# A change to a kernel

A Trainium2 kernel in Tile. Each change is traced through the code before it is run; then its result is given, and at the end why.

## The inputs

From the reference program:

~~~python
kernel_name = 'mk_hybrid_d1_jaxref_r4_695f6b'
~~~

The reference program's inputs, by name, type and shape:

~~~text
L0_attn_a_x: float32 [8, 512, 256]
L0_attn_a_Wp1: float32 [256, 256]
L0_attn_a_bp1: float32 [256]
L0_attn_a_Wp2: float32 [256, 256]
L0_attn_a_bp2: float32 [256]
L0_attn_a_conv_w: float32 [256, 256]
L0_attn_a_conv_b: float32 [256]
L0_attn_a_Wa: float32 [256, 256]
L0_attn_a_ba: float32 [256]
L0_attn_a_Wx: float32 [256, 256]
L0_attn_a_bx: float32 [256]
L0_attn_a_Lam: float32 [256]
L0_attn_a_Wp3: float32 [256, 256]
L0_attn_a_bp3: float32 [256]
L0_attn_b_x_re: float32 [512]
L0_attn_b_x_im: float32 [512]
L0_attn_b_nu_log: float32 [512]
L0_attn_b_theta_log: float32 [512]
L0_attn_b_gamma_log: float32 [512]
L0_attn_b_B_re: float32 [512, 256]
L0_attn_b_B_im: float32 [512, 256]
L0_attn_b_C_re: float32 [256, 512]
L0_attn_b_C_im: float32 [256, 512]
L0_attn_b_D: float32 [256, 256]
L0_ffn_qweights: int32 [6, 256, 256]
L0_ffn_scales: float32 [6, 256, 16]
L0_ffn_biases: float32 [6, 256]
L0_ffn_lora_a: float32 [6, 32, 256]
L0_ffn_lora_b: float32 [6, 256, 32]
L0_ffn_ln_gamma: float32 [3, 256]
L0_ffn_ln_beta: float32 [3, 256]
~~~

## The kernel

This version passes the check below. Lines that stand in the diff are not repeated here, as marked.

~~~python
# ... lines 1 to 3 stand in the diff
import concourse.tile as tile
from concourse import mybir
from concourse._compat import with_exitstack
from concourse.masks import make_identity
F32 = mybir.dt.float32
F32R = mybir.dt.float32r
I32 = mybir.dt.int32
AF = mybir.ActivationFunctionType
ALU = mybir.AluOpType
PSUM = bass.MemoryType.PSUM
P = 128
D = 256
NCH = 8
# ... lines 17 to 22 stand in the diff
        "x_re", "x_im", "theta", "nu", "gam"]
VW = [2] * 19 + [4] * 5
VOFF = dict(zip(VECS, np.cumsum([0] + VW[:-1]).tolist()))
VN = sum(VW)
INV_2PI = 0x28be60db9391054a7f09d5f47d4d377036d8a5664f10e4107f9458eaf7aef158
# ... lines 28 to 72 stand in the diff
    def col(name, j, n=1):
# ... lines 74 to 102 stand in the diff
        wtiles(name)
        split(WH[name], WL[name], src, eng_h, eng_l)
    def weight_half(name, k, src):
        if name not in WH:
            wtiles(name)
        A.activation(WH[name][:, k, :], src, AF.Copy)
        V.tensor_tensor(WL[name][:, k, :], src, WH[name][:, k, :], ALU.subtract)
# ... lines 110 to 118 stand in the diff
    V.memset(ones_f, 1.0 / D)
    eps_t = ctile([P, 1], F32, "eps")
    V.memset(eps_t, EPS)
    CE = [1.9875691500E-4, 1.3981999507E-3, 8.3334519073E-3, 4.1665795894E-2, 1.6666665459E-1, 5.0000001201E-1]
# ... lines 123 to 135 stand in the diff
        V.tensor_tensor(g, r, v, ALU.is_gt)
        eng.tensor_tensor(o, r, g, ALU.subtract)
        return o
    def pow2(k, n, eng):
        t = sm(n, I32)
        eng.tensor_scalar(t, k, 127.0, 8388608.0, ALU.add, ALU.mult)
        return t.bitcast(F32)
    def exp_cols(src, n, eng):
        x = sm(n)
        eng.tensor_scalar(x, src, -87.0, 88.0, ALU.max, ALU.min)
        v = sm(n)
        eng.tensor_scalar(v, x, LOG2E, 0.5, ALU.mult, ALU.add)
        k = sfloor(v, n, eng)
        r = sm(n)
        V.scalar_tensor_tensor(r, k, -LN2A, x, ALU.mult, ALU.add)
        r2 = sm(n)
        V.scalar_tensor_tensor(r2, k, -LN2B, r, ALU.mult, ALU.add)
        z = sm(n)
        eng.tensor_tensor(z, r2, r2, ALU.mult)
        y = sm(n)
        eng.tensor_scalar(y, r2, CE[0], CE[1], ALU.mult, ALU.add)
        for c in CE[2:]:
            t = sm(n)
            eng.tensor_tensor(t, y, r2, ALU.mult)
            y = sm(n)
            eng.tensor_scalar(y, t, c, 1.0, ALU.add, ALU.mult)
        t = sm(n)
        eng.tensor_tensor(t, y, z, ALU.mult)
        u = sm(n)
        eng.tensor_tensor(u, t, r2, ALU.add)
        p = pow2(k, n, eng)
        o = sm(n)
        V.scalar_tensor_tensor(o, u, 1.0, p, ALU.add, ALU.mult)
        return o
    def exp_cols_fma(src, n, eng):
        def fma(a, b, c):
            o = sm(n)
            for j in range(n):
                A.activation(o[:, j:j + 1], a[:, j:j + 1], AF.Identity,
                             scale=b[:, j:j + 1] if not isinstance(b, float) else b,
                             bias=c[:, j:j + 1])
            return o
        def cst(v):
            t = sm(n)
            eng.memset(t, v)
            return t
        x = sm(n)
        eng.tensor_scalar(x, src, -87.0, 88.0, ALU.max, ALU.min)
        v = fma(x, LOG2E, cst(0.5))
        k = sfloor(v, n, eng)
        r = fma(k, -LN2A, x)
        r = fma(k, -LN2B, r)
        z = sm(n)
        eng.tensor_tensor(z, r, r, ALU.mult)
        y = cst(CE[0])
        for c in CE[1:]:
            y = fma(y, r, cst(c))
        y = fma(y, z, r)
        p = pow2(k, n, eng)
        o = sm(n)
        V.scalar_tensor_tensor(o, y, 1.0, p, ALU.add, ALU.mult)
        return o
    lamv = col("Lam", 0, 2)
    nl = sm(2)
    V.tensor_scalar(nl, lamv, -1.0, 1.0, ALU.mult, ALU.mult)
    na = sm(2)
    V.tensor_tensor(na, nl, lamv, ALU.min)
    ex = exp_cols(na, 2, V)
    den = sm(2)
    V.tensor_scalar(den, ex, 2.0, 1.0, ALU.add, ALU.mult)
    rden = sm(2)
    V.reciprocal(rden, den)
    sq_ = sm(2)
    V.tensor_tensor(sq_, ex, rden, ALU.mult)
    s2 = sm(2)
    V.tensor_tensor(s2, sq_, sq_, ALU.mult)
    acc = sm(2)
    V.memset(acc, 1.0 / 17)
    for d in (15, 13, 11, 9, 7, 5, 3, 1):
        t = sm(2)
        V.tensor_tensor(t, acc, s2, ALU.mult)
        acc = sm(2)
        V.tensor_scalar(acc, t, 1.0 / d, 1.0, ALU.add, ALU.mult)
    lp = sm(2)
    V.scalar_tensor_tensor(lp, acc, 2.0, sq_, ALU.mult, ALU.mult)
    sp = sm(2)
    V.scalar_tensor_tensor(sp, nl, 0.0, lp, ALU.max, ALU.add)
    kk = ctile([P, 2], F32, "kk")
    V.tensor_scalar(kk, sp, -4.0, 1.0, ALU.mult, ALU.mult)
    hba = ctile([P, 4], F32, "hba")
    V.tensor_scalar(hba, col("ba", 0, 4), 0.5, 1.0, ALU.mult, ALU.mult)
# ... lines 227 to 235 stand in the diff
        ps = vbank()
        for h in range(2):
            T.matmul(ps[:, :D], wp2[:, h, mt * P:(mt + 1) * P], cwt[:, h, :], start=h == 0, stop=h == 1)
        weight_half("p2c", mt, ps[:, :D])
        ps = vbank()
        for h in range(2):
            T.matmul(ps[:, :1], cwt[:, h, mt * P:(mt + 1) * P], col("bp2", h), start=h == 0, stop=h == 1)
        V.tensor_tensor(bc[:, mt:mt + 1], ps[:, :1], col("conv_b", mt), ALU.add)
    weight("a", load_w(w_a[2]))
    weight("x", load_w(w_a[3]))
    w3 = load_w(w_a[4])
    w3h = stile()
# ... lines 248 to 331 stand in the diff
    def ffn_weight(l):
        q = load_w(q_t[l], dt=I32)
        scb = load_w(sc[l])
        lab = load_w(la[l], (32, 2, D))
        lat, lbt = lab[:, 0, :], lab[:, 1, :]
        w = stile()
        V.tensor_scalar(w, q, -7.5, 1.0 / 7.5, ALU.add, ALU.mult)
        V.tensor_tensor(w, w, scb, ALU.mult)
        for k in range(2):
            ps = vbank()
            T.matmul(ps[:, :D], lat[:, k * P:(k + 1) * P], lbt, start=True, stop=True)
            V.tensor_tensor(w[:, k, :], w[:, k, :], ps[:, :D], ALU.add)
        if l % 2 == 0:
            m = sm(2)
            V.tensor_reduce(m, w, axis=mybir.AxisListType.X, op=ALU.add)
            V.tensor_scalar(m, m, 1.0 / D, 1.0, ALU.mult, ALU.mult)
            for k in range(2):
                V.tensor_scalar(w[:, k, :], w[:, k, :], m[:, k:k + 1], 1.0, ALU.subtract, ALU.mult)
            ps = vbank()
            for k in range(2):
                T.matmul(ps[:, :1], ones_f, col(f"b{l}", k), start=k == 0, stop=k == 1)
            for k in range(2):
                V.tensor_tensor(cbias[:, l + k:l + k + 1], col(f"b{l}", k), ps[:, :1], ALU.subtract)
        weight(f"f{l}", w)
    def mean_of(s_tile):
        ps = vbank()
# ... lines 358 to 436 stand in the diff
        gam = exp_cols(col("gam", 0, 4), 4, G)
        g2, g2n = sm(4), sm(4)
        G.tensor_scalar(g2, gam, 2.0, 1.0, ALU.mult, ALU.mult)
        G.tensor_scalar(g2n, gam, -2.0, 1.0, ALU.mult, ALU.mult)
        th = exp_cols_fma(col("theta", 0, 4), 4, G)
        r = th
        parts = []
        for e in range(120, -12, -12):
            d_, dm = sm(4), sm(4)
            G.tensor_scalar(dm, r, 2.0 ** -e, MAGIC, ALU.mult, ALU.add)
            G.tensor_scalar(d_, dm, -MAGIC, 1.0, ALU.add, ALU.mult)
            r2 = sm(4)
            V.scalar_tensor_tensor(r2, d_, -(2.0 ** e), r, ALU.mult, ALU.add)
            parts.append((e, d_))
            r = r2
        tot = sm(4)
        G.tensor_scalar(tot, r, 1.0 / (2.0 * np.pi), 1.0, ALU.mult, ALU.mult)
        def frac(v):
            t, o = sm(4), sm(4)
            G.tensor_scalar(t, v, MAGIC, -MAGIC, ALU.add, ALU.add)
            G.tensor_tensor(o, v, t, ALU.subtract)
            return o
        for e, d_ in parts:
            pa, pb, pc = turn_parts(e)
            for p_ in (pc, pb):
                t = sm(4)
                V.scalar_tensor_tensor(t, d_, p_, tot, ALU.mult, ALU.add)
                tot = t
            a_ = sm(4)
            G.tensor_scalar(a_, d_, pa, 1.0, ALU.mult, ALU.mult)
            t = sm(4)
# ... lines 468 to 474 stand in the diff
        V.scalar_tensor_tensor(cs, sh_, -2.0, sh_, ALU.mult, ALU.mult)
        lre, lim = sm(4), sm(4)
        V.scalar_tensor_tensor(lre, cs, 1.0, mod, ALU.add, ALU.mult)
        G.tensor_tensor(lim, sn, mod, ALU.mult)
        xr, xi = col("x_re", 0, 4), col("x_im", 0, 4)
        def mul(a, b):
            t = sm(4)
            G.tensor_tensor(t, a, b, ALU.mult)
            return t
        cre, cim = sm(4), sm(4)
        G.tensor_tensor(cre, mul(lre, xr), mul(lim, xi), ALU.subtract)
        G.tensor_tensor(cim, mul(lre, xi), mul(lim, xr), ALU.add)
# ... lines 487 to 494 stand in the diff
        for i, cc, gg in ((0, cre2, g2), (1, cim2, g2n)):
            for j in range(2):
                bn, ct = load_w(b_nat[i][:, 2 * j:2 * j + 2]), load_w(bc_t[i][:, 2 * j:2 * j + 2])
                for h in range(2):
                    for jb in range(2):
                        T.matmul(acc_c[jb][:, :1], ct[:, h, jb * P:(jb + 1) * P], cc[:, 2 * j + h:2 * j + h + 1], start=n == 0, stop=n == 7)
                    G.tensor_scalar(ct[:, h, :], ct[:, h, :], gg[:, 2 * j + h:2 * j + h + 1], 1.0, ALU.mult, ALU.mult)
                    for ib in range(2):
                        T.matmul(acc_m[ib][:, :D], bn[:, h, ib * P:(ib + 1) * P], ct[:, h, :], start=n == 0, stop=n == 7)
                    n += 1
        for jb in range(2):
            V.tensor_copy(cb[:, jb:jb + 1], acc_c[jb][:, :1])
        for ib in range(2):
            V.tensor_tensor(dt_[:, ib, :], dt_[:, ib, :], acc_m[ib][:, :D], ALU.add)
        weight("m", dt_)
    def exp_neg(v):
# ... lines 511 to 547 stand in the diff
    a = {k: np.asarray(v) for k, v in inputs.items()}
    def get(block, name):
        return a[f"L0_{block}_{name}"]
    def rows(w):
        return w.reshape(-1, P, w.shape[-1]).transpose(1, 0, 2)
    def cols(v):
        return v.reshape(-1, P).T
    x = get("attn_a", "x")
    bias, gamma, beta = get("ffn", "biases"), get("ffn", "ln_gamma"), get("ffn", "ln_beta")
    parts = {n: get("attn_a", n) for n in ("bp1", "bp2", "conv_b", "ba", "bx", "Lam", "bp3")}
    parts.update({f"b{i}": bias[i] for i in range(6)})
    parts.update({f"g{i}": gamma[i] for i in range(3)})
    parts.update({f"e{i}": beta[i] for i in range(3)})
    parts.update({"x_re": get("attn_b", "x_re"), "x_im": get("attn_b", "x_im"), "theta": get("attn_b", "theta_log"),
                  "nu": get("attn_b", "nu_log"), "gam": get("attn_b", "gamma_log")})
    ins = {
        "x_tok": x.reshape(NCH, 4, P, D).transpose(0, 2, 1, 3),
        "x_cm": x.reshape(NCH, TOK, 2, P).transpose(0, 3, 2, 1),
        "w_a": np.stack([rows(get("attn_a", "Wp1").T), rows(get("attn_a", "Wp2")), rows(get("attn_a", "Wa").T),
                         rows(get("attn_a", "Wx").T), rows(get("attn_a", "Wp3").T)]),
        "c_t": rows(get("attn_a", "conv_w").T),
        "q_t": np.stack([rows(w.T) for w in get("ffn", "qweights")]),
        "sc": np.stack([rows(np.repeat(w, 16, axis=1).T) for w in get("ffn", "scales")]),
        "la": np.stack([get("ffn", "lora_a"), get("ffn", "lora_b").transpose(0, 2, 1)], axis=2),
        "b_nat": np.stack([rows(get("attn_b", "B_re")), rows(get("attn_b", "B_im"))]),
        "bc_t": np.stack([rows(get("attn_b", "C_re").T), rows(get("attn_b", "C_im").T)]),
        "d_t": rows(get("attn_b", "D").T),
        "vecs": np.concatenate([cols(parts[n]) for n in VECS], axis=1),
    }
    nc = bacc.Bacc("TRN2", target_bir_lowering=False, num_devices=1)
    arrays = {f"in_{n}": np.ascontiguousarray(v) for n, v in ins.items()}
    args = [nc.dram_tensor(n, v.shape, mybir.dt.from_np(v.dtype), kind="ExternalInput").ap() for n, v in arrays.items()]
    args.append(nc.dram_tensor("out_0", (NCH, P, 2, TOK), F32, kind="ExternalOutput").ap())
    with tile.TileContext(nc) as tc:
        hybrid_kernel(tc, *args)
    r = run_bass_kernel_spmd(nc, [arrays], core_ids=[0])
    y = r.results[0]["out_0"]
    return np.ascontiguousarray(y.transpose(0, 3, 2, 1).reshape(NCH, TOK, D))
~~~

## The check

Each version is built for the chip and then run in the instruction-level simulator with its race detector on. The run must end, and the outputs must be finite and agree with the reference within bounds. A version can fail by a data race, a semaphore race, a deadlock, NaN or inf, wrong values, a read of memory that it has not written, or a refusal by the build. The simulator fills memory that was never written with NaN and refuses most reads of bytes that still belong to an earlier tile. Tile gives a tile its slot at its first write; tiles of one tag take their slots in the order in which the code first writes them, while other ready work may be reordered; a deadlock over slots is found when the kernel is built.

## Change 1, to the kernel above

~~~diff
--- before.py
+++ after.py
@@ -1,3 +1,4 @@
+import heapq
 from contextlib import ExitStack
 import numpy as np
 import concourse.bass as bass
@@ -17,6 +18,13 @@
 TOK = 512
 GRP = 4
 AG = 2
+NY, NW = 4, 2
+RING = {"sm": 64, "hh": 2, "gh": 2, "z": 5, "u4": 4, "t2": 27, "bst": 2, "bmv": 2, "bve": 2, "rq_i": 2, "rq_j": 2, "rq_t": 4, "rq_y": 4}
+TA, TF, TB = 15.0, 5.8, 4.2
+DE, DG, DM = 6.0, 7.0, 10.0
+F0 = NCH * TA + 6
+B0 = F0 + 3 * NCH * TF
+F1 = B0 + NCH * TB
 EPS = 1e-5
 VECS = ["bp1", "bp2", "conv_b", "ba", "bx", "Lam", "bp3",
         "b0", "b1", "b2", "b3", "b4", "b5", "g0", "g1", "g2", "e0", "e1", "e2",
@@ -28,45 +36,254 @@
 def turn_parts(e):
     f = (INV_2PI << e) % (1 << 256)
     return [float(((f >> (256 - 12 * (i + 1))) & 0xFFF) / 2.0 ** (12 * (i + 1))) for i in range(3)]
+class Buf:
+    def __init__(self, pool, tag, slots, shape, dtype, name):
+        self.pool, self.tag, self.slots, self.shape, self.dtype, self.name = pool, tag, slots, tuple(shape), dtype, name
+        self.parts = self.shape[1] if len(self.shape) == 3 else 1
+        self.tile, self.last = None, [None] * self.parts
+        self.readers = [[] for _ in range(self.parts)]
+        self.first, self.users = None, 0
+    def get(self):
+        if self.tile is None:
+            self.tile = self.pool.tile(list(self.shape), self.dtype, tag=self.tag, bufs=max(self.slots, 1), name=self.name)
+        return self.tile
+class View:
+    def __init__(self, buf, steps=(), shape=None, parts=None, whole=True):
+        self.buf, self.steps, self.whole = buf, steps, whole
+        self.shape = buf.shape if shape is None else shape
+        self.parts = range(buf.parts) if parts is None else parts
+    def __getitem__(self, idx):
+        shape = np.broadcast_to(np.int8(0), self.shape)[idx].shape
+        parts = self.parts
+        if self.whole and self.buf.parts > 1 and isinstance(idx, tuple) and len(idx) > 1:
+            k = idx[1]
+            parts = [k] if isinstance(k, int) else list(range(self.buf.parts))[k]
+        return View(self.buf, self.steps + (lambda a: a[idx],), shape, parts, False)
+    def bitcast(self, dt):
+        return View(self.buf, self.steps + (lambda a: a.bitcast(dt),), self.shape, self.parts, self.whole)
+    def as_shape(self, *free):
+        names = "abc"[:len(self.shape) - 1]
+        new = "xyz"[:len(free)]
+        flat = "p " + " ".join(names) + " -> p (" + " ".join(names) + ")"
+        split = "p (" + " ".join(new) + ") -> p " + " ".join(new)
+        dims = dict(zip(new, free))
+        return View(self.buf, self.steps + (lambda a: a.rearrange(flat).rearrange(split, **dims),),
+                    (self.shape[0],) + free, self.parts, False)
+    def ap(self):
+        a = self.buf.get()
+        for f in self.steps:
+            a = f(a)
+        return a
+class Op:
+    __slots__ = "i eng method args kw dur table phase deps nblock succ allocs frees start end".split()
+class Program:
+    def __init__(self, nc, tc):
+        self.nc, self.tc, self.ops = nc, tc, []
+        self.engines = {"PE": nc.tensor, "ACT": nc.scalar, "DVE": nc.vector, "POOL": nc.gpsimd, "SP": nc.sync}
+        self.phase, self.table = 0, None
+        self.tags = {}
+    def engine(self, name):
+        program = self
+        class Proxy:
+            def __getattr__(self, method):
+                return lambda *a, **k: program.add(name, method, a, k)
+        return Proxy()
+    def add(self, eng, method, args, kw):
+        o = Op()
+        o.i, o.eng, o.method, o.args, o.kw = len(self.ops), eng, method, args, kw
+        o.dur = duration(eng, method, args, kw)
+        o.table = TABLE.get(args[2]) if method == "activation" else None
+        if o.table and o.table != self.table:
+            self.table, self.phase = o.table, self.phase + 1
+        o.phase = self.phase if o.table else None
+        deps, o.allocs = set(), []
+        o.succ, o.frees = [], []
+        views = [v for v in list(args) + list(kw.values()) if isinstance(v, View)]
+        for n, v in enumerate(views):
+            write = v is args[0]
+            b = v.buf
+            if b.first is None:
+                assert write, (method, b.name)
+                b.first = o
+                if b.slots:
+                    o.allocs.append(b)
+            elif b.slots:
+                deps.add(b.first)
+            for p in v.parts:
+                if b.last[p] is not None:
+                    deps.add(b.last[p])
+                if write:
+                    deps.update(b.readers[p])
+        for v in views:
+            for p in v.parts:
+                if v is args[0]:
+                    v.buf.last[p], v.buf.readers[p] = o, []
+                else:
+                    v.buf.readers[p].append(o)
+        for b in {v.buf for v in views}:
+            if b.slots:
+                b.users += 1
+                o.frees.append(b)
+        deps.discard(o)
+        o.deps = deps
+        for d in deps:
+            d.succ.append(o)
+        o.nblock = len(deps)
+        self.ops.append(o)
+    def schedule(self):
+        free_at = {e: 0.0 for e in self.engines}
+        slots, order = {}, {}
+        for o in self.ops:
+            for b in o.allocs:
+                slots.setdefault(b.tag, [0.0] * b.slots)
+                order.setdefault(b.tag, []).append(b)
+        for q in order.values():
+            q.reverse()
+        left, ended = {}, {}
+        phases = {}
+        for o in self.ops:
+            if o.phase is not None:
+                phases[o.phase] = phases.get(o.phase, 0) + 1
+        phase, table, dma = 1, None, 0.0
+        ready = {e: [] for e in self.engines}
+        for o in self.ops:
+            if o.nblock == 0:
+                ready[o.eng].append(o)
+        done = []
+        while len(done) < len(self.ops):
+            best = None
+            for e, q in ready.items():
+                cand, lim = [], None
+                for o in q:
+                    if o.phase is not None and o.phase != phase:
+                        continue
+                    t = free_at[e]
+                    for d in o.deps:
+                        t = max(t, d.end + (SEM if d.eng != e else 0.0))
+                    if o.table and o.table != table:
+                        t += SWITCH
+                    ok = True
+                    for b in o.allocs:
+                        if order[b.tag][-1] is not b or not slots[b.tag]:
+                            ok = False
+                            break
+                        t = max(t, min(slots[b.tag]) + SEM)
+                    if ok:
+                        cand.append((t, o))
+                if not cand:
+                    continue
+                lim = min(t for t, _ in cand) + SLACK[e]
+                t, o = min(((t, o) for t, o in cand if t <= lim), key=lambda x: x[1].i)
+                if best is None or (t, o.i) < (best[0], best[1].i):
+                    best = (t, o)
+            if best is None:
+                import collections
+                rest=[o for o in self.ops if o not in set(done)]
+                for o in rest[:6]: print(len(done), o.i,o.eng,o.method,o.phase,phase,[(b.tag,b.name,order[b.tag][-1].name,len(slots[b.tag])) for b in o.allocs],[ (d.i,d.eng) for d in o.deps if d in rest],[str(v.buf.name) for v in o.args if isinstance(v,View)])
+                print({t:len(v) for t,v in slots.items()})
+                print([b.name+str(b.first.i) for b in left if left[b]>0 and b.tag in('t2','v','y','w')])
+            assert best is not None, "no instruction can go on"
+            t, o = best
+            ready[o.eng].remove(o)
+            o.start, o.end = t, t + o.dur
+            if o.eng == "SP":
+                free_at["SP"] = t + 0.06
+                dma = max(dma, t) + o.dur
+                o.end = dma + 2.0
+            else:
+                free_at[o.eng] = o.end
+            if o.table:
+                table = o.table
+                phases[o.phase] -= 1
+                while phases.get(phase) == 0:
+                    phase += 1
+            for b in o.allocs:
+                order[b.tag].pop()
+                q = slots[b.tag]
+                q.remove(min(q))
+                left[b] = b.users
+            for b in o.frees:
+                left[b] -= 1
+                ended[b] = max(ended.get(b, 0.0), o.end)
+                if left[b] == 0:
+                    slots[b.tag].append(ended[b])
+            for s in o.succ:
+                s.nblock -= 1
+                if s.nblock == 0:
+                    ready[s.eng].append(s)
+            done.append(o)
+        self.time = max(o.end for o in done)
+        return sorted(done, key=lambda o: o.start)
+    def write(self):
+        table = None
+        done = self.schedule()
+        with self.tc.manual_schedule():
+            for o in done:
+                if o.table and o.table != table:
+                    table = o.table
+                    self.nc.scalar.preload_act_table_set(table)
+                args = [a.ap() if isinstance(a, View) else a for a in o.args]
+                kw = {k: a.ap() if isinstance(a, View) else a for k, a in o.kw.items()}
+                getattr(self.engines[o.eng], o.method)(*args, **kw)
+TABLE = {AF.Gelu: "gelu_and_others", AF.Tanh: "gelu_and_others", AF.Exp: "natural_log_exp_and_others",
+         AF.Ln: "natural_log_exp_and_others", AF.Sqrt: "sqrt_and_others", AF.Sin: "trig_and_small"}
+SEM, SWITCH = 0.2, 1.28
+SLACK = {"PE": 0.05, "ACT": 0.1, "DVE": 0.1, "POOL": 0.1, "SP": 0.0}
+def in_psum(v):
+    return isinstance(v, View) and v.buf.tag in ("y", "w", "v")
+def duration(eng, method, args, kw):
+    out = args[0]
+    n = int(np.prod(out.shape[1:]))
+    if eng == "SP":
+        return n * out.shape[0] * 4 / 2.5e5
+    if eng == "PE":
+        if method == "transpose":
+            return 0.213
+        r = args[1].buf.dtype
+        return max(n * (4 if r is F32 else 1) / 2400.0, 0.11) + 0.003
+    psum = any(in_psum(v) for v in list(args) + list(kw.values()))
+    if eng == "ACT":
+        ptrs = sum(isinstance(kw.get(k), View) for k in ("scale", "bias"))
+        return 0.1 + n / 1200.0 + 0.093 * ptrs
+    if eng == "DVE":
+        if method in ("tensor_copy", "tensor_scalar", "tensor_single_scalar") and not psum:
+            return 0.067 + n / 1920.0
+        return 0.067 + n / 960.0
+    if method == "tensor_tensor":
+        return 0.1 + n / 465.0
+    return 0.1 + n / 1000.0
 @with_exitstack
 def hybrid_kernel(ctx: ExitStack, tc: tile.TileContext, x_tok, x_cm, w_a, c_t, q_t, sc, la, b_nat, bc_t, d_t, vecs, out):
     nc = tc.nc
-    V, G, A, T = nc.vector, nc.gpsimd, nc.scalar, nc.tensor
+    prog = Program(nc, tc)
+    V, G, A, T, S = (prog.engine(e) for e in ("DVE", "POOL", "ACT", "PE", "SP"))
     const = ctx.enter_context(tc.tile_pool(name="const", bufs=1))
-    stage = ctx.enter_context(tc.tile_pool(name="stage", bufs=5))
-    pool = {"ring": None}
-    psy = ctx.enter_context(tc.tile_pool(name="psy", bufs=5, space=PSUM))
-    psv = ctx.enter_context(tc.tile_pool(name="psv", bufs=3, space=PSUM))
+    ring = ctx.enter_context(tc.tile_pool(name="ring", bufs=1))
+    psum = ctx.enter_context(tc.tile_pool(name="psum", bufs=1, space=PSUM))
     uid = [0]
     def nm(s):
         uid[0] += 1
         return f"{s}_{uid[0]}"
     def ctile(shape, dt, name):
-        return const.tile(shape, dt, tag=name, name=name)
-    def rtile(tag, bufs, dt=F32, shape=(P, 2, TOK)):
-        return pool["ring"].tile(list(shape), dt, tag=tag, bufs=bufs, name=nm(tag))
+        return View(Buf(const, name, 0, shape, dt, name))
+    def rtile(tag, dt=F32, shape=(P, 2, TOK)):
+        return View(Buf(ring, tag, RING[tag], shape, dt, nm(tag)))
+    def half(dt=F32, shape=(P, TOK)):
+        return rtile("t2", dt, shape)
     def stile(shape=(P, 2, D), dt=F32):
-        return stage.tile(list(shape), dt, tag="stg", name=nm("stg"))
+        return half(dt, shape)
+    def lo_tiles():
+        return [half(F32R), half(F32R)]
+    def bank(tag, bufs):
+        return View(Buf(psum, tag, bufs, (P, TOK), F32, nm(tag)))
     def ybank():
-        return psy.tile([P, TOK], F32, tag="y", name=nm("y"))
+        return bank("y", NY)
+    def wbank():
+        return bank("w", NW)
     def vbank():
-        return psv.tile([P, TOK], F32, tag="v", name=nm("v"))
-    cur = {"mark": None, "ops": [], "set": None}
-    NOSYNC = mybir.DependencyInfo(mybir.DependencyClass.NoSync, mybir.DependencyReason.DATA)
-    def phase(table):
-        if cur["set"] == table:
-            return
-        m = A.preload_act_table_set(table)
-        for o in cur["ops"] + ([cur["mark"]] if cur["mark"] is not None else []):
-            tc.add_manual_dep(m.ins, o.ins.name, NOSYNC, reason="table order")
-        cur.update(mark=m, ops=[], set=table)
+        return bank("v", 8 - NY - NW)
     def act(out_ap, in_ap, func, **kw):
-        i = A.activation(out_ap, in_ap, func, **kw)
-        if func not in (AF.Identity, AF.Copy, AF.Square, AF.Relu):
-            tc.add_manual_dep(i.ins, cur["mark"].ins.name, NOSYNC, reason="table order")
-            cur["ops"].append(i)
-        return i
-    GELU, EXPLN, SQRT = "gelu_and_others", "natural_log_exp_and_others", "sqrt_and_others"
+        A.activation(out_ap, in_ap, func, **kw)
     vec = ctile([P, VN], F32, "vec")
     X = [ctile([P, 2, TOK], F32, f"X{c}") for c in range(NCH)]
     H = [ctile([P, 2, TOK], F32, f"H{c}") for c in range(NCH)]
@@ -74,29 +291,26 @@
         return vec[:, VOFF[name] + j: VOFF[name] + j + n]
     def load_w(src, shape=(P, 2, D), dt=F32):
         t = stile(shape, dt)
-        nc.sync.dma_start(t, src)
+        S.dma_start(t, src)
         return t
-    xt = {}
     def load_x(c):
-        xt[c] = rtile("xt", 2, F32, (P, 4, D))
-        nc.sync.dma_start(xt[c], x_tok[c])
-    attn = ExitStack()
-    pool["ring"] = attn.enter_context(tc.tile_pool(name="attn", bufs=1, reuse_waits="tile"))
+        S.dma_start(X[c].as_shape(4, D), x_tok[c])
     load_x(0)
-    nc.sync.dma_start(vec, vecs)
+    S.dma_start(vec, vecs)
     WH, WL = {}, {}
     def split(dst_h, dst_l, src, eng_h=V, eng_l=G):
         if eng_h is A:
             A.activation(dst_h, src, AF.Copy)
         else:
             eng_h.tensor_copy(dst_h, src)
-        if eng_l is G:
-            G.tensor_tensor(dst_l, src, dst_h, ALU.subtract)
+        if isinstance(dst_l, list):
+            for k, d in enumerate(dst_l):
+                eng_l.tensor_tensor(d, src[:, k, :], dst_h[:, k, :], ALU.subtract)
         else:
-            V.tensor_tensor(dst_l, src, dst_h, ALU.subtract)
+            eng_l.tensor_tensor(dst_l, src, dst_h, ALU.subtract)
     def wtiles(name):
         if name in "p1 p2c a x p3".split():
-            WH[name], WL[name] = rtile(f"wh_{name}", 1, F32R, (P, 2, D)), rtile(f"wl_{name}", 1, F32R, (P, 2, D))
+            WH[name], WL[name] = half(F32R, (P, 2, D)), half(F32R, (P, 2, D))
         else:
             WH[name], WL[name] = ctile([P, 2, D], F32R, f"wh_{name}"), ctile([P, 2, D], F32R, f"wl_{name}")
     def weight(name, src, eng_h=V, eng_l=G):
@@ -110,9 +324,11 @@
     wp1 = load_w(w_a[0])
     wp2 = load_w(w_a[1])
     cwt = load_w(c_t)
-    load_x(1)
+    for c in range(1, NCH):
+        load_x(c)
     ident = ctile([P, P], F32, "ident")
-    make_identity(nc, ident)
+    make_identity(nc, ident.buf.get())
+    ident.buf.first = ident
     ones_r = ctile([P, P], F32R, "ones_r")
     V.memset(ones_r.bitcast(F32), 1.0 / D)
     ones_f = ctile([P, P], F32, "ones_f")
@@ -123,13 +339,9 @@
     LOG2E, LN2A, LN2B = 1.44269504088896341, 0.693359375, -2.12194440e-4
     MAGIC = 12582912.0
     sm_n = [0]
-    SM = 360
-    sm_t = ctile([P, 4 * SM], F32, "small")
     def sm(n, dt=F32):
         sm_n[0] += 1
-        assert sm_n[0] <= SM
-        t = sm_t[:, 4 * sm_n[0] - 4: 4 * sm_n[0] - 4 + n]
-        return t if dt is F32 else t.bitcast(dt)
+        return View(Buf(ring, "sm", RING["sm"], (P, n), dt, nm("sm")))
     def sfloor(v, n, eng):
         r, g, o = sm(n), sm(n), sm(n)
         eng.tensor_scalar(r, v, MAGIC, -MAGIC, ALU.add, ALU.add)
@@ -227,9 +439,9 @@
     def mm3(ps, name, xh, xl, mt):
         sl = slice(mt * P, (mt + 1) * P)
         wh, wl = WH[name], WL[name]
-        seq = [(w, x, k) for k in range(2) for w, x in ((wh, xh), (wl, xh))] + [(wh, xl, k) for k in range(2)]
+        seq = [(w, xh[:, k, :], k) for k in range(2) for w in (wh, wl)] + [(wh, xl[k], k) for k in range(2)]
         for n, (w, x, k) in enumerate(seq):
-            T.matmul(ps, w[:, k, sl], x[:, k, :], start=n == 0, stop=n == len(seq) - 1)
+            T.matmul(ps, w[:, k, sl], x, start=n == 0, stop=n == len(seq) - 1)
     weight("p1", wp1)
     bc = ctile([P, 2], F32, "bc")
     for mt in range(2):
@@ -248,84 +460,88 @@
     V.tensor_scalar(w3h, w3, 0.5, 1.0, ALU.mult, ALU.mult)
     weight("p3", w3h)
     def rsqrt_cols(v, n, eng):
-        sh, y0 = rtile("rq_i", 2, I32, (P, n)), rtile("rq_j", 2, I32, (P, n))
+        sh, y0 = rtile("rq_i", I32, (P, n)), rtile("rq_j", I32, (P, n))
         eng.tensor_single_scalar(sh, v.bitcast(I32), 1, op=ALU.arith_shift_right)
         eng.tensor_scalar(y0, sh, -1.0, 1597463007.0, ALU.mult, ALU.add)
         y = y0.bitcast(F32)
         for i in range(3):
-            t = rtile("rq_t", 4, F32, (P, n))
+            t = rtile("rq_t", F32, (P, n))
             V.scalar_tensor_tensor(t, y, -0.5, y, ALU.mult, ALU.mult)
-            u = rtile("rq_t", 4, F32, (P, n))
+            u = rtile("rq_t", F32, (P, n))
             eng.tensor_tensor(u, t, v, ALU.mult)
-            w = rtile("rq_y", 4, F32, (P, n))
+            w = rtile("rq_y", F32, (P, n))
             V.scalar_tensor_tensor(w, u, 1.5, y, ALU.add, ALU.mult)
             y = w
         return y
-    XC, TR = {}, {}
-    def a_front(c):
-        nc.sync.dma_start(X[c], x_cm[c])
-        t = xt[c]
-        st = rtile("bst", 2, F32, (P, 4, 6))
-        mv = rtile("bmv", 2, F32, (P, 4, 2))
+    def pair_at(c, at):
+        return (c // AG * AG + AG - 1) * TA + at + (c % AG) * 1.0
+    def recurrent(c):
+        t0 = c * TA
+        yield t0 - 8
+        t = X[c].as_shape(4, D)
+        st = rtile("bst", F32, (P, 4, 6))
+        mv = rtile("bmv", F32, (P, 4, 2))
         for s in range(4):
             V.bn_stats(st[:, s, :], t[:, s, :])
             V.bn_aggr(mv[:, s, :], st[:, s, :])
-        ve = rtile("bve", 2, F32, (P, 4))
+        ve = rtile("bve", F32, (P, 4))
         V.tensor_scalar(ve, mv[:, :, 1], EPS, 1.0, ALU.add, ALU.mult)
         rs = rsqrt_cols(ve, 4, V)
         for s in range(4):
             V.tensor_scalar(t[:, s, :], t[:, s, :], mv[:, s, 0:1], rs[:, s:s + 1], ALU.subtract, ALU.mult)
-        xh, xl = rtile("hh", 2, F32R), rtile("hl", 2, F32R)
+        yield t0 - 2
+        xh, xl = rtile("hh", F32R), lo_tiles()
         for k in range(2):
             ps = vbank()
             for s in range(4):
                 T.transpose(ps[:, s * P:(s + 1) * P], t[:, s, k * P:(k + 1) * P], ident)
             A.activation(xh[:, k, :], ps, AF.Copy)
-            V.tensor_tensor(xl[:, k, :], ps, xh[:, k, :], ALU.subtract)
-        if c + 2 < NCH:
-            load_x(c + 2)
+            V.tensor_tensor(xl[k], ps, xh[:, k, :], ALU.subtract)
+        S.dma_start(X[c], x_cm[c])
+        yield t0
+        xc = rtile("z")
+        for mt in range(2):
+            y = ybank()
+            mm3(y, "p2c", xh, xl, mt)
+            A.activation(xc[:, mt, :], y, AF.Relu, bias=bc[:, mt:mt + 1])
+        ch, cl = rtile("gh", F32R), lo_tiles()
+        split(ch, cl, xc, V, G)
+        yield t0 + 2.6
         for mt in range(2):
             y = ybank()
             mm3(y, "p1", xh, xl, mt)
             act(H[c][:, mt, :], y, AF.Gelu, bias=col("bp1", mt))
-        xc = XC[c] = rtile("z", 4)
-        for mt in range(2):
-            y = ybank()
-            mm3(y, "p2c", xh, xl, mt)
-            A.activation(xc[:, mt, :], y, AF.Relu, bias=bc[:, mt:mt + 1])
-        ch, cl = rtile("gh", 2, F32R), rtile("gl", 2, F32R)
-        split(ch, cl, xc, V, G)
-        tr = TR[c] = rtile("tr", 2)
+        yield t0 + 7.8
+        tr = rtile("u4")
         for mt in range(2):
             y = ybank()
             mm3(y, "a", ch, cl, mt)
             act(tr[:, mt, :], y, AF.Tanh, bias=hba[:, mt:mt + 1], scale=0.5)
+        yield t0 + 10.4
         for mt in range(2):
             y = ybank()
             mm3(y, "x", ch, cl, mt)
-            ti = rtile("ti", 1, F32, (P, TOK))
+            ti = half()
             act(ti, y, AF.Tanh, bias=hba[:, 2 + mt:3 + mt], scale=0.5)
             V.scalar_tensor_tensor(xc[:, mt, :], ti, 1.0, xc[:, mt, :], ALU.add, ALU.mult)
-    W_ = {}
-    def a_exp(c):
-        tr = TR[c]
+        yield pair_at(c, 13)
         for mt in range(2):
             act(tr[:, mt, :], tr[:, mt, :], AF.Exp, bias=kk[:, mt:mt + 1], scale=kk[:, mt:mt + 1])
-        w = W_[c] = rtile("w", 2)
+        w = rtile("u4")
         G.tensor_tensor(w, tr, tr, ALU.mult)
         G.tensor_scalar(w, w, 1.0, 0.0, ALU.min, ALU.max)
-    def a_sqrt(c):
-        act(W_[c], W_[c], AF.Sqrt, scale=-1.0, bias=1.0)
-    def a_back(c):
-        xc, tr, w = XC[c], TR[c], W_[c]
+        yield pair_at(c, 15)
+        act(w, w, AF.Sqrt, scale=-1.0, bias=1.0)
         V.tensor_tensor(xc, xc, w, ALU.mult)
         for mt in range(2):
             V.tensor_tensor_scan(w[:, mt, :], tr[:, mt, :], xc[:, mt, :], 0.0, ALU.mult, ALU.add)
+        yield pair_at(c, 15) + (c % AG) * TA + 7
         V.tensor_tensor(xc, H[c], w, ALU.mult)
-        mh, ml = rtile("gh", 2, F32R), rtile("gl", 2, F32R)
+        mh, ml = rtile("gh", F32R), lo_tiles()
         split(mh, ml, xc, V, G)
+        yield pair_at(c, 15) + (c % AG) * TA + 10
         for mt in range(2):
-            y = ybank()
+            y = wbank()
             mm3(y, "p3", mh, ml, mt)
             V.scalar_tensor_tensor(X[c][:, mt, :], y, col("bp3", mt), X[c][:, mt, :], ALU.add, ALU.add)
     cbias = ctile([P, 6], F32, "cbias")
@@ -358,79 +574,82 @@
         T.matmul(ps, ones_f, s_tile, start=True, stop=True)
         return ps
     def var_of(sq):
-        s = rtile("s", 2, F32, (P, TOK))
+        s = half()
         G.tensor_tensor(s, sq[:, 0, :], sq[:, 1, :], ALU.add)
-        sh, sl = rtile("sh", 2, F32R, (P, TOK)), rtile("sl", 2, F32R, (P, TOK))
+        sh, sl = half(F32R), half(F32R)
         split(sh, sl, s, V, V)
+        return sh, sl
+    def rstd_of(parts):
+        sh, sl = parts
         ps = vbank()
         T.matmul(ps, ones_r, sh, start=True, stop=False)
         T.matmul(ps, ones_r, sl, start=False, stop=True)
-        return ps
-    def rstd_of(ps):
-        l = rtile("rs", 3, F32, (P, TOK))
+        l = half()
         act(l, ps, AF.Ln, bias=eps_t)
         act(l, l, AF.Exp, scale=-0.5)
         return l
     def norm_front(c):
-        s = rtile("s", 2, F32, (P, TOK))
+        s = half()
         G.tensor_tensor(s, X[c][:, 0, :], X[c][:, 1, :], ALU.add)
         ps = mean_of(s)
         for k in range(2):
             V.tensor_tensor(H[c][:, k, :], X[c][:, k, :], ps, ALU.subtract)
-        sq = rtile("sq", 2)
+        sq = rtile("u4")
         A.activation(sq, H[c], AF.Square)
         return var_of(sq)
     def norm_back(c, ps):
         r = rstd_of(ps)
         for k in range(2):
             V.tensor_tensor(H[c][:, k, :], H[c][:, k, :], r, ALU.mult)
-        hh, hl = rtile("hh", 3, F32R), rtile("hl", 3, F32R)
+    def h_split(c):
+        hh, hl = rtile("hh", F32R), lo_tiles()
         split(hh, hl, H[c], A, G)
         return hh, hl
-    Z = {}
-    def f_first(c, blk):
-        if blk == 0:
-            hh, hl = norm_back(c, norm_front(c))
-        else:
-            hh, hl = rtile("hh", 3, F32R), rtile("hl", 3, F32R)
-            split(hh, hl, H[c], A, G)
-        sq = rtile("sq", 2)
-        z = Z[c] = rtile("z", 6)
-        ys = []
-        for mt in range(2):
-            y = ybank()
-            mm3(y, f"f{2 * blk}", hh, hl, mt)
-            A.activation(sq[:, mt, :], y, AF.Square, bias=cbias[:, 2 * blk + mt:2 * blk + mt + 1])
-            ys.append(y)
-        r = rstd_of(var_of(sq))
-        for mt in range(2):
-            V.scalar_tensor_tensor(z[:, mt, :], ys[mt], cbias[:, 2 * blk + mt:2 * blk + mt + 1], r, ALU.add, ALU.mult)
-    def f_second(c, blk):
-        z = Z.pop(c)
-        for mt in range(2):
-            act(z[:, mt, :], z[:, mt, :], AF.Gelu, scale=col(f"g{blk}", mt), bias=col(f"e{blk}", mt))
-        gh, gl = rtile("gh", 3, F32R), rtile("gl", 3, F32R)
-        split(gh, gl, z, V, V)
-        dst = H[c]
-        if blk == 2:
-            G.tensor_tensor(X[c], H[c], X[c], ALU.add)
-            dst = X[c]
-        for mt in range(2):
-            y = ybank()
-            mm3(y, f"f{2 * blk + 1}", gh, gl, mt)
-            V.scalar_tensor_tensor(dst[:, mt, :], y, col(f"b{2 * blk + 1}", mt), dst[:, mt, :], ALU.add, ALU.add)
-    groups = [range(g * GRP, (g + 1) * GRP) for g in range(NCH // GRP)]
-    def ffn(last):
+    def g_at(t0, n):
+        k = n % GRP
+        return t0 + (GRP - 1 - k) * TF + DG + k * 1.1
+    def ffn(c, start, last):
         for blk in range(3):
-            for g in groups:
-                phase(EXPLN)
-                for c in g:
-                    f_first(c, blk)
-                phase(GELU)
-                for c in g:
-                    f_second(c, blk)
-                    if last and blk == 2:
-                        nc.sync.dma_start(out[c], X[c])
+            n = blk * NCH + c
+            t0 = start + n * TF
+            if blk == 0:
+                yield t0 - 14
+                ps = norm_front(c)
+                yield t0 - 6
+                norm_back(c, ps)
+            yield t0 - 4
+            hh, hl = h_split(c)
+            yield t0
+            sq = rtile("u4")
+            ys = []
+            for mt in range(2):
+                y = ybank()
+                mm3(y, f"f{2 * blk}", hh, hl, mt)
+                A.activation(sq[:, mt, :], y, AF.Square, bias=cbias[:, 2 * blk + mt:2 * blk + mt + 1])
+                ys.append(y)
+            ps = var_of(sq)
+            yield t0 + DE
+            r = rstd_of(ps)
+            z = rtile("z")
+            for mt in range(2):
+                V.scalar_tensor_tensor(z[:, mt, :], ys[mt], cbias[:, 2 * blk + mt:2 * blk + mt + 1], r, ALU.add, ALU.mult)
+            yield g_at(t0, n)
+            for mt in range(2):
+                act(z[:, mt, :], z[:, mt, :], AF.Gelu, scale=col(f"g{blk}", mt), bias=col(f"e{blk}", mt))
+            yield t0 + (GRP - 1) * TF + DM - 3
+            gh, gl = rtile("gh", F32R), lo_tiles()
+            split(gh, gl, z, V, V)
+            dst = H[c]
+            if blk == 2:
+                G.tensor_tensor(X[c], H[c], X[c], ALU.add)
+                dst = X[c]
+            yield t0 + (GRP - 1) * TF + DM
+            for mt in range(2):
+                y = wbank()
+                mm3(y, f"f{2 * blk + 1}", gh, gl, mt)
+                V.scalar_tensor_tensor(dst[:, mt, :], y, col(f"b{2 * blk + 1}", mt), dst[:, mt, :], ALU.add, ALU.add)
+        if last:
+            S.dma_start(out[c], X[c])
     cb = ctile([P, 2], F32, "cb")
     def lru_prep():
         mod = exp_cols(exp_neg(exp_cols(col("nu", 0, 4), 4, G)), 4, G)
@@ -468,7 +687,6 @@
             G.tensor_tensor(t, frac(a_), tot, ALU.add)
             tot = frac(t)
         sn, sh_ = sm(4), sm(4)
-        phase("trig_and_small")
         act(sn, tot, AF.Sin, scale=2.0 * np.pi)
         act(sh_, tot, AF.Sin, scale=np.pi)
         cs = sm(4)
@@ -487,8 +705,8 @@
         cre2, cim2 = sm(4), sm(4)
         G.tensor_scalar(cre2, cre, 2.0, 1.0, ALU.mult, ALU.mult)
         G.tensor_scalar(cim2, cim, -2.0, 1.0, ALU.mult, ALU.mult)
-        dt_ = rtile("dt", 1, F32, (P, 2, D))
-        nc.sync.dma_start(dt_, d_t)
+        dt_ = stile()
+        S.dma_start(dt_, d_t)
         acc_c = [vbank(), vbank()]
         acc_m = [ybank(), ybank()]
         n = 0
@@ -511,37 +729,42 @@
         t = sm(4)
         G.tensor_scalar(t, v, -1.0, 1.0, ALU.mult, ALU.mult)
         return t
-    def lru():
-        for g in groups:
-            phase(EXPLN)
-            for c in g:
-                hh, hl = norm_back(c, norm_front(c))
-                for mt in range(2):
-                    y = ybank()
-                    mm3(y, "m", hh, hl, mt)
-                    V.scalar_tensor_tensor(X[c][:, mt, :], y, cb[:, mt:mt + 1], X[c][:, mt, :], ALU.add, ALU.add)
-    for c0 in range(0, NCH, AG):
-        g = range(c0, c0 + AG)
-        phase(GELU)
-        for c in g:
-            a_front(c)
-        phase(EXPLN)
-        for c in g:
-            a_exp(c)
-        phase(SQRT)
-        for c in g:
-            a_sqrt(c)
-        for c in g:
-            a_back(c)
+    def lru(c):
+        t0 = B0 + c * TB
+        yield t0 - 14
+        ps = norm_front(c)
+        yield t0 - 6
+        norm_back(c, ps)
+        yield t0 - 4
+        hh, hl = h_split(c)
+        yield t0
+        for mt in range(2):
+            y = wbank()
+            mm3(y, "m", hh, hl, mt)
+            V.scalar_tensor_tensor(X[c][:, mt, :], y, cb[:, mt:mt + 1], X[c][:, mt, :], ALU.add, ALU.add)
+    def prep():
         for l in range(6):
-            if l * NCH // 6 in g:
-                ffn_weight(l)
-    lru_prep()
-    attn.close()
-    pool["ring"] = ctx.enter_context(tc.tile_pool(name="ffn", bufs=1, reuse_waits="tile"))
-    ffn(False)
-    lru()
-    ffn(True)
+            yield 6 + l * 14
+            ffn_weight(l)
+        yield 90
+        lru_prep()
+    def chunk(c):
+        yield from recurrent(c)
+        yield from ffn(c, F0, False)
+        yield from lru(c)
+        yield from ffn(c, F1, True)
+    def run(programs):
+        heap = [(next(p), i) for i, p in enumerate(programs)]
+        heapq.heapify(heap)
+        while heap:
+            t, i = heapq.heappop(heap)
+            try:
+                heapq.heappush(heap, (next(programs[i]), i))
+            except StopIteration:
+                pass
+    run([chunk(c) for c in range(NCH)] + [prep()])
+    prog.write()
+    print("predicted", prog.time)
 def kernel(**inputs):
     import concourse.bacc as bacc
     from concourse.bass_utils import run_bass_kernel_spmd
~~~

### Trace

1. The hunks, in order.
- Constants: `NY, NW = 4, 2`, `RING` slot counts (`t2` 27, `z` 5, `u4` 4, `hh` 2, `gh` 2, `sm` 64), and timing constants.
- `Buf`, `View`, `Program`: instructions are recorded, list-scheduled with slot counts per tag, sorted by `start`, and emitted under `tc.manual_schedule()`.
- Pools: one SBUF `ring`, and one PSUM pool with tags `y` (4), `w` (2), `v` (2). The manual table-order edges are removed.
- `load_x` writes token-major data into `X[c].as_shape(4, D)`. Low halves become two `t2` tiles. Attention weights move to `t2`.
- `make_identity` runs at once on a real tile. `sm` becomes a ring of 64.
- `recurrent`, `ffn`, `lru` and `prep` become generators merged by a heap on yielded times.

2. PSUM. 4 + 2 + 2 = 8 banks, each `(P, TOK)` fp32 = 2 KiB, which fills the 8 banks exactly.

3. SBUF per partition.
- X and H: 16 × 4096 = 65536 B.
- Constant weights f0..f5 and m: 14 × 2048 = 28672 B.
- ident, ones_r, ones_f: 1536 B. vec (58 columns, 232 B) and the small constants add about 0.5 KiB.
- Ring: hh 8192, gh 8192, z 20480, u4 16384, t2 55296, total 108544 B.
- sm: 64 × 32 = 2048 B. bst, bmv, bve and rq: under 1 KiB.
- Sum: 65536 + 28672 + 1536 + 108544 + 2048 = 206336 B, plus about 1.5 KiB, near 207900 B. The Trainium skill's "SBUF — State Buffer" page gives about 208 KiB usable (212992 B). The margin is roughly 5 KiB, so it fits.

4. Reuse of `X[c]`. A view from `as_shape` keeps `parts` = range(2) with `whole=False`, so every slice counts as touching both parts. `S.dma_start(X[c], x_cm[c])` is recorded after the transposes of `t`, and `deps.update(b.readers[p])` places it behind them. Since `o.start` is at least `d.end`, the sorted emission keeps every dependency, and Tile derives the WAR wait from the emitted accesses. The residual read `X[c][:, mt, :]` at p3 follows that DMA through `b.last`.

5. `ident`. `ident.buf.first = ident` skips the write assertion. `slots` is 0, so no dependency on `first` is added. `make_identity` is emitted before `prog.write()`, so its writes precede every transpose in trace order.

6. Slots in the scheduler. An instruction that allocates needs `order[b.tag][-1] is b` and a free slot, so the scheduler picks the first writes of a tag in record order. An operation with a table needs `o.phase == phase`. An unsatisfiable cycle ends at `assert best is not None`. The question is whether record order ever demands more slots than a tag holds before a freeing instruction can run.

7. Phases in the attention part (TA = 15). Chunks 0 and 1 record Gelu at 2.6 and 17.6, and Tanh at 7.8, 10.4, 22.8 and 25.4. `pair_at` gives Exp at 28 and 29 and Sqrt at 30 and 31. Chunk 2's Gelu comes at 32.6. The first table recorded is Gelu, which is phase 1 and matches `phase = 1`.

8. `u4` in attention. tr0 (7.8), tr1 (22.8), w0 (28) and w1 (29) take all 4 slots. tr0 is freed by the scan recorded at 30, before tr2 at 37.8. w0 is freed at 37 and w1 at 31 + 15 + 7 = 53. tr3 (52.8) finds w1 and tr2 held. At 58 and 59 the live set is tr2, tr3, w2, w3 = 4. The count never passes 4.

9. `gh` and `z`. The `gh` order is ch0 (0), ch1 (15), ch2 (30), mh0 (37), ch3 (45), mh1 (53). ch2 lives until 40.4, mh0 until 40, so at most 2 are live at 37. For `z`, xc0 lives 0 to 37, xc1 15 to 53, xc2 from 30 and xc3 from 45, so at most 3 of 5.

10. `t2` in attention.
- Initial allocation: wp1, wp2, cwt, then ten weight halves and the staged loads. Staged tiles are freed by their splits, which depend only on tiles earlier in the order. Ten stay live until chunk 7.
- Low tiles add xl 2, cl 2, ml 2 and ti. `ffn_weight` adds q, scb, lab and w.
- The peak is about 10 + 7 + 4 = 21, within 27.

11. `lru_prep` at 90, recorded in one piece.
- `acc_c` takes both `v` banks. `acc_m` takes two `y` banks. Attention `y` banks are freed inside their own segment.
- Its Sin phase falls after Exp and Sqrt of chunk 4 (88, then 90, where index 4 pops before index 8) and before Sqrt of chunk 5 (91). Sin depends only on small-tile arithmetic.
- Is `sm` 64 enough? The range reduction has 11 trips, e = 120 down to 0, and keeps 11 `d_` tiles live, together with mod, g2, g2n and tot. `exp_cols_fma` tiles live briefly.
- Tiles allocated as a group, such as `r, g, o`, enter the order at their first write. The live count stays near 20, well under 64.

12. FFN timing (F0 = 126, TF = 5.8), with t0 = F0 + 5.8n.
- `y` pair n is allocated at t0 and freed at t0 + 6, after pair n+1 at t0 + 5.8. Four are live. Pair n+2 at t0 + 11.6 finds pair n freed by an earlier-recorded instruction, so 4 banks suffice.
- Gelu for a group with base T falls at T + 24.4, 25.5, 26.6 and 27.7. The last rstd of the group is at T + 23.4 and the next group's first is at T + 29.2.
- In block 0, `norm_back` records Ln/Exp at t0 − 6, for example T + 23.0 and T + 28.8, both outside the Gelu window.
- `z` lives from t0 + 6 to t0 + 24.4, an 18.4 span over a 5.8 pitch, so 4 of 5.
- `hh` lives from t0 − 4 to t0. `gh` lives from t0 + 24.4 to t0 + 27.4. Neither exceeds 2.

13. Data order across blocks. Each chunk is a single generator, so its record order is its program order, even when a yielded time goes backwards. Block b+1's `h_split` at t0 + 46.4 − 4 follows the write of H at t0 + 27.4. Chunk 7's attention ends at 121 + 15 + 10 = 146, before its norm at 126 + 40.6 − 14 = 152.6. Chunk 0's FFN starts at 112, overlapping attention chunks 6 and 7. w6 and w7 (118, 119) plus tr6 and tr7 fill `u4`. The `sq` of chunk 0 at 112 is freed in its own segment. Chunk 1's `sq` at 117.8 is also freed in its own segment. Chunk 2's at 123.6 comes after the scans at 120 and 121 free the tr tiles.

14. Values. `mm3` now uses `xl[k]` as the low half for k, which `split` writes from `src[:, k, :]`. `var_of` returns `sh, sl`, and `rstd_of` issues the same two matmuls. `Relu` and `Gelu` read the same `xh` and `xl`. The output DMA follows block 2 through `b.last`. The weights f0..f5 (recorded by 76) and m (90) precede their first use.

15. Weighing. The counts fit every ring by record order, and SBUF fits with a narrow margin. The riskiest new access is `S.dma_start(X[c], x_cm[c])` over bytes the transposes read, and `deps.update(b.readers[p])` closes it. The remaining risks are a slot cycle when Tile replays the sorted order and the narrow space margin. The forecast is a pass.

Verdict before the run: it passes the check (chance of passing: 62 in 100).

### Result

The version passed the check.

## Why change 1 passed

A near version deadlocked:

~~~text
DeadlockException: Deadlock detected!
Tile ident_64 (needed by I-65, InstMemset from concourse/masks.py::197) is waiting for a slot of tag 'ident' (without tag= or offset=, a tile's tag is its name) of pool 'const'.
Tile ones_r_73 (needed by I-74, InstMemset from kernel.py::227) is waiting for a slot of tag 'ones_r' (without tag= or offset=, a tile's tag is its name) of pool 'const'.
Tile X0_71 (needed by I-72, InstDMACopy from kernel.py::227) is waiting for a slot of tag 'X0' (without tag= or offset=, a tile's tag is its name) of pool 'const'.
  line 804, in kernel: with tile.TileContext(nc) as tc:
~~~

From that version to this one:

~~~diff
--- before.py
+++ after.py
@@ -46,5 +46,5 @@
     def get(self):
         if self.tile is None:
-            self.tile = self.pool.tile(list(self.shape), self.dtype, tag=self.tag, bufs=self.slots, name=self.name)
+            self.tile = self.pool.tile(list(self.shape), self.dtype, tag=self.tag, bufs=max(self.slots, 1), name=self.name)
         return self.tile
 class View:
~~~

The weak place is `ctile`, which builds `Buf(const, name, 0, shape, dt, name)`. The 0 is a flag for `Program`: `if b.slots:` keeps constants out of `allocs`, `frees` and the slot count. The same field reaches Tile in `Buf.get`, and `bufs=max(self.slots, 1)` turns it into one real slot per constant tag. Each constant has its own tag, so one slot is enough. The `RING` and PSUM tags all have 2 or more slots, and the `max` leaves them unchanged.

The near version passed `bufs=self.slots`, which is 0 for every constant. Its message names `ident_64`, `ones_r_73` and `X0_71`. All three come from `ctile`, and each waits at its first write (I-65, I-74, I-72) for a slot of its tag in pool 'const'. A tag with no slot never serves that write. `Program.schedule` cannot see this, because it counts no constants.

The rule comes from the message and the code. It is likely, though inferred, that `bufs=0` overrides the pool's `bufs=1`. Before the change, `const.tile(shape, dt, tag=name, name=name)` passed no `bufs`, so the pool's 1 applied. A chip run: not run.

The trace in hindsight. The forecast was right. Steps 2, 3 and 8 to 13 decided it, and their byte, bank and time counts recompute. The trace never tested `bufs=max(self.slots, 1)`: step 5 noted "`slots` is 0" only for dependencies, and step 3 assumed one slot per constant.

Step 10 is false in "Staged tiles are freed by their splits": `wp2` and `cwt` are last read by matmuls, and `w3` by `tensor_scalar`. Step 14 is too wide in saying that `split` writes `xl[k]`: for `p1` and `p2c` the line `V.tensor_tensor(xl[k], ps, xh[:, k, :], ALU.subtract)` writes it from PSUM.

Step 15 rested on `tc.manual_schedule()`, whose code is not printed. `t2` in the FFN and the `lru` overlap went uncounted. The pass settles those, the slot cycle and the SBUF margin, for the build and simulator only.

To carry over. When a change wraps `pool.tile` in its own buffer class, follow every value of the slot field, a flag such as 0 for constants included, to the `bufs=` argument. Confirm that each tag gets at least one slot.
